# A change to a kernel

A Trainium2 kernel in raw Bass. Each change is traced through the code before it is run; then its result is given, and at the end why.

## The inputs

From the reference program:

~~~python
kernel_name = 'mk_audio_tower_d1_tok_audfeat2048_r4_778e33'
~~~

The reference program's inputs, by name, type and shape:

~~~text
x: float32 [64, 125, 64]
L0_tok_W: float32 [1024, 512]
L0_tok_b: float32 [512]
L0_tok_g1: float32 [1024]
L0_tok_b1: float32 [1024]
L0_tok_g2: float32 [512]
L0_tok_b2: float32 [512]
L0_attn_w_gate: float32 [2816, 512]
L0_attn_g_gate: float32 [512]
L0_attn_w_down: float32 [512, 1408]
L0_attn_g_down: float32 [1408]
L0_ffn_router_w: float32 [32, 512]
L0_ffn_w_gate: float32 [32, 512, 192]
L0_ffn_w_up: float32 [32, 512, 192]
L0_ffn_w_down: float32 [32, 192, 512]
~~~

## The kernel

This version passes the check below. Parts that the changes do not touch are left out, as marked.

~~~python
import concourse.bass as bass
from concourse import mybir
from contextlib import ExitStack
F32 = mybir.dt.float32
F32R = mybir.dt.float32r
BF16 = mybir.dt.bfloat16
F16 = mybir.dt.float16
I32 = mybir.dt.int32
ALU = mybir.AluOpType
ACT = mybir.ActivationFunctionType
AX = mybir.AxisListType
NB, NPATCH, TIN, FEAT = 64, 7, 16, 64
TOK = NB * NPATCH
NG, G = 4, TOK // 4
KIN = TIN * FEAT
KC = KIN // 128
D = 512
DC = D // 128
I1 = 1408
IC = I1 // 128
NE, TOPK, IE = 32, 8, 192
# ... lines 22 to 26 left out
WG = 2 * 4 * IE
# ... lines 28 to 31 left out
EPS6, EPS5 = 1e-6, 1e-5
N_ROOTS = 6 * NG
# ... lines 34 to 37 left out
def pieces(g):
    runs = []
    t = g * G
    while t < (g + 1) * G:
        size = min(NB - t % NB, (g + 1) * G - t)
        runs.append((t - g * G, t // NB, t % NB, size))
        t += size
# ... lines 45 to 64 left out
def program(nc, x, w_tok, b_tok, g1, b1, g2, b2, w_in, g_in, w_down, g_down, w_router, we_gate, we_up, we_down, out):
# ... lines 66 to 68 left out
    with ctx:
        def sb(name, shape, dt):
            return ctx.enter_context(nc.sbuf_tensor(name, shape, dt))
        def sem(name):
            return ctx.enter_context(nc.semaphore(name))
# ... lines 74 to 76 left out
        def late(cols, dt=F32):
            at[0] += cols
            return big[:, at[0] - cols:at[0]].bitcast(dt) if dt != F32 else big[:, at[0] - cols:at[0]]
        rows = late(NG * ROW)[0:G, :].rearrange("p (g r) -> p g r", g=NG)
        q2 = late(I1 // 2, BF16)[0:G, :]
        got = late(2 * ROW).rearrange("p (s r) -> p s r", s=2)
        xr_t = late(DC * G).rearrange("p (c t) -> p c t", c=DC)
# ... lines 84 to 88 left out
        swi = late(2 * I1)[0:G, :].rearrange("p (s i) -> p s i", s=2)
        swg = late(2 * I1)[0:G, :].rearrange("p (s i) -> p s i", s=2)
# ... lines 91 to 98 left out
        w_t = sb("w_t", [128, DC * 2 * I1], BF16)
        w_t4 = w_t[:, :].rearrange("p (c o) -> p c o", c=DC)
# ... lines 101 to 104 left out
        wtok_h = whl_flat[:, 0:KC * D].rearrange("p (c n) -> p c n", c=KC)
        wtok_l = whl_flat[:, KC * D:2 * KC * D].rearrange("p (c n) -> p c n", c=KC)
        yh = sb("yh", [P, 2, D], F32R)
        yl = sb("yl", [P, 2, D], F32R)
        patch_parts = [(whl_flat[:, 2 * KC * D:2 * KC * D + KC * G], whl_flat[:, 2 * KC * D + KC * G:2 * KC * D + 2 * KC * G]),
                       (yh[:, :, :].rearrange("p s d -> p (s d)")[:, 0:KC * G],
                        yl[:, :, :].rearrange("p s d -> p (s d)")[:, 0:KC * G])]
        patch_h = [high.rearrange("p (b t) -> p b t", b=2) for high, _ in patch_parts]
        patch_l = [low.rearrange("p (b t) -> p b t", b=2) for _, low in patch_parts]
        raw = sb("raw", [128, 2, WCOLS], F32)
        raw_flat = raw[:, :, :].rearrange("p s c -> p (s c)")
        wtok_raw = raw_flat[:, 0:KC * D].rearrange("p (c n) -> p c n", c=KC)
        q2_t = raw_flat[:, WCOLS:WCOLS + IC * TOK // 2].bitcast(BF16).rearrange("p (c t) -> p c t", c=IC)
        w_down_last = sb("w_down_last", [128, I1], F32)
        w_down_raw = [raw_flat[:, m * I1:(m + 1) * I1] for m in range(DC - 1)] + [w_down_last[:, :]]
        h = sb("h", [G, NG, D], F32)
        h_work = sb("h_work", [G, D], F32)
        q1_t = sb("q1_t", [128, DC, TOK], BF16)
        q1 = sb("q1", [G, 2, D], BF16)
        bias_bc = sb("bias_bc", [G, D], F32)
        g2_bc = sb("g2_bc", [G, D], F32)
        b2_bc = sb("b2_bc", [G, D], F32)
        gin_bc = sb("gin_bc", [G, D], F32)
        gdn_bc = sb("gdn_bc", [G, I1], F32)
        g1_c = sb("g1_c", [128, KC], F32)
        b1_c = sb("b1_c", [128, KC], F32)
        stats = sb("stats", [G, 2, 6], F32)
        mv = sb("mv", [G, 2], F32)
        ssq = sb("ssq", [G, 8], F32)
        amax = sb("amax", [G, 8], F32)
        qscale = sb("qscale", [G, 1], F32)
# ... lines 136 to 142 stand in the diff
        wmean = sb("wmean", [128, 2], F32)
        wscale = sb("wscale", [128, 2], F32)
        ident = sb("ident", [128, 128], F32)
        ident16 = sb("ident16", [128, 128], BF16)
        ones = sb("ones", [128, 128], F32)
        minus_half = sb("minus_half", [G, 1], F32)
        root_in = sb("root_in", [G, N_ROOTS], F32)
        root_out = sb("root_out", [G, N_ROOTS], F32)
        before = sb("before", [G, NG, TOK], BF16)
        rw_raw = sb("rw_raw", [NE, D], F32)
        rw_t = sb("rw_t", [128, DC, NE], F32)
# ... lines 154 to 166 left out
        count = sb("count", [NE, 1], F32)
# ... lines 168 to 193 left out
        hl = sb("hl", [IH, 2, P], F32R)
        sel = sb("sel", [P, 2, TOK], F32R)
        ps = ctx.enter_context(nc.psum_tensor("ps", [128, 8, 512], F32))
        def bank(b, n=1):
            return ps[:, b:b + n, :].rearrange("p b c -> p (b c)")
        def levels_of(w):
            return w.bitcast(BF16)[:, 0::2]
        def patch_bank(g):
            b = (0, 6)[g % 2]
            return ps[:, b:b + 2, 0:4 * G]
# ... lines 204 to 209 stand in the diff
        ld_gu = [sem(f"ld_gu{n}") for n in range(2)]
        ld_dn = [sem(f"ld_dn{n}") for n in range(2)]
        ld_pa = [sem(f"ld_pa{n}") for n in range(2)]
        ld_ps = [sem(f"ld_ps{n}") for n in range(2)]
        ld_got = [sem(f"ld_got{n}") for n in range(2)]
        dve_chain = sem("dve_chain")
        pool_chain = sem("pool_chain")
        root_ready = sem("root_ready")
        root_done = sem("root_done")
        act_chain = sem("act_chain")
# ... lines 220 to 224 left out
        wtok_h_ready = sem("wtok_h_ready")
        wtok_l_ready = sem("wtok_l_ready")
        tok_done = sem("tok_done")
        tok_read = sem("tok_read")
        bias_done = sem("bias_done")
        bias_read = sem("bias_read")
        norm_ready = sem("norm_ready")
        affine_ready = sem("affine_ready")
        q1_ready = sem("q1_ready")
        q1t_done = sem("q1t_done")
# ... lines 235 to 242 stand in the diff
        scales_ready = sem("scales_ready")
        gate_done = sem("gate_done")
        value_done = sem("value_done")
        sig_ready = sem("sig_ready")
        gate_read = sem("gate_read")
        swi_ready = sem("swi_ready")
        ssq2_ready = sem("ssq2_ready")
        swg_ready = sem("swg_ready")
        fscale_ready = sem("fscale_ready")
        scaled_ready = sem("scaled_ready")
        q2_ready = sem("q2_ready")
# ... lines 254 to 258 left out
        rw_done = sem("rw_done")
        rw_ready = sem("rw_ready")
# ... lines 261 to 314 left out
        def _(sp):
            for g in range(NG):
                for p, n, b, size in pieces(g):
                    sp.dma_start(xt[p:p + size, g, :],
                                 x[b:b + size, n * TIN:(n + 1) * TIN, :].rearrange("b t f -> b (t f)")
                                 ).then_inc(ld_x[g], 16)
                if g < 2:
                    sp.dma_start(raw_flat[:, g * 4 * D:(g + 1) * 4 * D],
                                 w_tok.rearrange("(p c) n -> p (c n)", c=KC)[:, g * 4 * D:(g + 1) * 4 * D]
                                 ).then_inc(ld_wtok[g], 16)
            for dst, src, n in ((bias_bc, b_tok, D), (g2_bc, g2, D), (b2_bc, b2, D), (gin_bc, g_in, D)):
                sp.dma_start(dst[:, :], bcast(src, n)).then_inc(ld_vec, 16)
# ... lines 327 to 329 left out
            sp.dma_start(gdn_bc[:, :], bcast(g_down, I1)).then_inc(ld_late, 16)
            sp.dma_start(rw_raw[:, :], w_router).then_inc(ld_late, 16)
            sp.wait_ge(wtok_l_ready, 2)
            sp.wait_ge(bias_done, 1)
            for m in range(DC):
                sp.dma_start(w_down_raw[m], wdown_v[:, m, :]).then_inc(ld_wdown[m], 16)
# ... lines 336 to 372 left out
            for g in range(NG):
                sp.wait_ge(fin_ready, g + 1)
                for p, n, b, size in pieces(g):
                    sp.dma_start(out[b:b + size, n, :], fin[p:p + size, g, :]).then_inc(out_done, 16)
            sp.wait_ge(out_done, 16 * sum(len(pieces(g)) for g in range(NG)))
        @block.gpsimd
        def _(pool):
            chain = [0]
            def link(ins):
                chain[0] += 1
                ins.then_inc(pool_chain, 1)
                pool.wait_ge(pool_chain, chain[0])
            link(nc.gpsimd.memset(ones[:, :], 1.0))
            link(nc.gpsimd.memset(ident[:, :], 0.0))
            link(nc.gpsimd.affine_select(out=ident[:, :], in_=ident[:, :], compare_op=ALU.not_equal, fill=1.0,
                                         base=0, pattern=[[-1, 128]], channel_multiplier=1))
            link(nc.gpsimd.tensor_copy(ident16[:, :], ident[:, :]))
            link(nc.gpsimd.memset(minus_half[:, :], -0.5))
# ... lines 391 to 396 stand in the diff
            link(nc.gpsimd.memset(before_e[:, :], 1.0))
            nc.gpsimd.affine_select(out=before_e[:, :], in_=before_e[:, :], compare_op=ALU.is_gt, fill=0.0,
                                    base=0, pattern=[[1, NE]], channel_multiplier=-1).then_inc(consts, 1)
            nc.gpsimd.memset(ones16[:, :], 1.0).then_inc(consts, 1)
            for t, pattern, mult in ((iota_e, [[0, 1]], 1), (iota_e16, [[0, 1]], 1), (iota_t, [[1, NT]], 0),
                                     (trow, [[1, TOK]], 0), (iota_p, [[0, 1]], 1)):
                nc.gpsimd.iota(t[:, :], pattern=pattern, base=0, channel_multiplier=mult,
                               allow_small_or_imprecise_dtypes=True).then_inc(consts, 1)
# ... lines 405 to 432 stand in the diff
                root(2)
                affine(g)
            root()
            down_gain(0)
            root()
            down_gain(1)
            root()
            for g in range(2, NG):
                down_gain(g)
                root(2)
            root(2)
# ... lines 444 to 447 left out
            def split_low(st, d):
                s = st.slot(d)
                wait(pool, guh_ready, st.upto(d))
                for n in range(2):
                    cols = slice(n * WG // 2, (n + 1) * WG // 2)
                    last = nc.gpsimd.tensor_tensor(whl[:, s, 1, cols], raw[:, s, cols],
                                                   whl[:, s, 0, cols].bitcast(F32), ALU.subtract)
# ... lines 455 to 467 left out
            for st in steps(pool, half):
                if st.last:
                    continue
                split_low(st, 2)
                wait(pool, idx_ready, st.upto(3))
                wait(pool, xt_done, st.upto(1))
                wait(pool, gate_col, st.upto(1))
                pool.sem_inc(gather_go, 1)
                if st.first:
                    gather(first_idx, 3, 1)
                else:
# ... lines 479 to 490 stand in the diff
            def patch_high(g):
                act.wait_ge(t1_done, g + 1)
                if g >= 2:
                    act.wait_ge(tok_done, g - 1)
                nc.scalar.activation(patch_h[g % 2], patch_bank(g), ACT.Copy).then_inc(ph_ready, 1)
            scrapped = []
            def scrap(sem_, count):
                if scrapped:
                    act.wait_ge(*scrapped.pop())
                scrapped.append((sem_, count))
            def abs_in(n):
                act.wait_ge(ld_win[n // 2], 16)
# ... lines 503 to 509 stand in the diff
                                     bank(4)[:, 0:DC * G // 2].bitcast(BF16).rearrange("p (c t) -> p c t", c=DC),
                                     ACT.Copy).then_inc(q1t_ready, 1)
            def sign_w(n):
                act.wait_ge(wt_done, n + 1)
                src = bank(6 + n % 2).bitcast(BF16)
                if n < 11:
                    dst = w_t4[:, :, 2 * n * 128:(2 * n + 2) * 128].rearrange("p c (b q) -> p b c q", b=2)
                    src = src.rearrange("p (b c q) -> p b c q", b=2, c=DC)
                else:
                    c0 = 2 * (n - 11)
                    w = min(2, IC - c0)
                    dst = wd_t[:, c0:c0 + w, :].rearrange("p c d -> p (c d)")
                    src = src[:, 0:w * D]
                nc.scalar.activation(dst, src, ACT.Sign, bias=minus_one[:, 0:1]).then_inc(wt_ready, 1)
            split_tok_high(0)
            split_tok_high(1)
            patch_high(0)
            patch_high(1)
            abs_in(0)
            abs_in(1)
            patch_high(2)
            abs_in(2)
            abs_in(3)
            patch_high(3)
# ... lines 534 to 550 stand in the diff
                act.wait_ge(gate_done, g + 1)
                if g >= 2:
                    act.wait_ge(swg_ready, g - 1)
                nc.scalar.activation(swi[:, g % 2, :], bank(0, 3)[0:G, 0:I1], ACT.Sigmoid, scale=deq[:, g:g + 1]
                                     ).then_inc(sig_ready, 1)
            def square2(g):
                act.wait_ge(swi_ready, g + 1)
                scrap(ssq2_ready, g + 1)
                nc.scalar.activation(junk[0:G, 0:I1], swi[:, g % 2, :], ACT.Square, accum_out=ssq[:, 4 + g:5 + g]
                                     ).then_inc(ssq2_ready, 1)
            def scale2(g):
                act.wait_ge(fscale_ready, g + 1)
                nc.scalar.activation(swg[:, g % 2, :], swg[:, g % 2, :], ACT.Identity, scale=fscale[:, g:g + 1],
                                     bias=magic[0:G, 0:1]).then_inc(scaled_ready, 1)
            def copy_q2t(g):
# ... lines 566 to 568 left out
                for (a, b), src in ((Q2T_A, bank(6)), (Q2T_B, bank(7))):
                    last = nc.scalar.activation(q2_t[:, a:b, g * G:(g + 1) * G],
                                                src[:, 0:(b - a) * G // 2].bitcast(BF16).rearrange("p (c t) -> p c t", t=G),
                                                ACT.Copy)
                last.then_inc(q2t_ready, 1)
            def copy_xrt(g):
                act.wait_ge(xrt_done, g + 1)
                if g:
                    act.wait_ge(logit_done, g)
                nc.scalar.activation(xr_t[:, :, :], bank(7)[:, 0:DC * G].rearrange("p (c t) -> p c t", c=DC), ACT.Copy
# ... lines 579 to 589 stand in the diff
                    square2(g + 1)
                scale2(g)
                if g + 2 < NG:
                    sigmoid(g + 2)
                if g:
                    copy_xrt(g - 1)
                copy_q2t(g)
            copy_xrt(3)
            for g in range(NG):
                act.wait_ge(max_ready, g + 1)
                nc.scalar.activation(expo[:, g, :], logits[:, g, :], ACT.Exp, bias=neg_max[:, g:g + 1],
                                     accum_out=esum[:, g:g + 1]).then_inc(exp_ready, 1)
            def gu_high(st, d):
                s = st.slot(d)
                act.wait_ge(ld_gu[s], 2 * st.dma(d))
                nc.scalar.activation(whl[:, s, 0, 0:WG], raw[:, s, 0:WG], ACT.Copy).then_inc(guh_ready, 1)
            def down_high(st, d):
                s = st.slot(d)
                act.wait_ge(ld_dn[s], st.dma(d))
                nc.scalar.activation(whl[0:IH, s, 0, WG:WCOLS], raw[0:IH, s, WG:WCOLS], ACT.Copy).then_inc(dnh_ready, 1)
            def x_high(st, d):
                act.wait_ge(xt_done, st.upto(d))
                nc.scalar.activation(xh[:, :, :], bank(6).rearrange("p (c t) -> p c t", c=4), ACT.Copy
# ... lines 613 to 619 left out
            for st in steps(act, half):
                if not st.last:
# ... lines 622 to 625 left out
                    nc.scalar.activation(hh[:, :, :], bank(5)[0:IH, 0:2 * P].rearrange("p (c t) -> p c t", c=2), ACT.Copy
                                         ).then_inc(hh_ready, 1)
                if not st.first and not (st.last and st.u == 1):
# ... lines 629 to 631 left out
                    nc.scalar.activation(yh[:, s, :], bank(7), ACT.Copy, scale=gate[:, s:s + 1]).then_inc(yh_ready, 1)
# ... lines 633 to 636 left out
        def _(pe):
# ... lines 638 to 640 left out
                return nc.tensor.matmul(dst, al, bh, start=False, stop=stop)
            def transpose_patch(g):
                pe.wait_ge(xhat_ready, g + 1)
                if g >= 2:
                    pe.wait_ge(pl_ready, g - 1)
                dst = patch_bank(g)
                for c in range(KC):
                    last = nc.tensor.transpose(dst[:, c // 4, (c % 4) * G:(c % 4 + 1) * G], xt[:, g, c::KC],
                                               ident[0:G, 0:G])
                last.then_inc(t1_done, 1)
# ... lines 651 to 657 stand in the diff
                last.then_inc(bias_done, 1)
            def tok_product(g):
                acc = bank(2 + g % 2)[0:G, :]
                pe.wait_ge(pl_ready, g + 1)
                if g == 0:
                    pe.wait_ge(wtok_l_ready, 2)
                if g >= 2:
                    pe.wait_ge(tok_read, g - 1)
                for c in range(KC):
                    cols = slice((c % 4) * G, (c % 4 + 1) * G)
                    last = three(acc, patch_h[g % 2][:, c // 4, cols], patch_l[g % 2][:, c // 4, cols],
                                 wtok_h[:, c, :], wtok_l[:, c, :], c == 0, c == KC - 1)
                last.then_inc(tok_done, 1)
            def transpose_q1(g):
                pe.wait_ge(q1_ready, g + 1)
                if g:
                    pe.wait_ge(q1t_ready, g)
                for c in range(DC):
# ... lines 676 to 685 stand in the diff
                    pe.wait_ge(wt_ready, n - 1)
                dst = bank(6 + n % 2).bitcast(BF16)
                if n < 11:
                    pairs = [(levels_of(w_in_raw[:, 2 * n + b, c * 128:(c + 1) * 128]), b * DC + c)
                             for b in range(2) for c in range(DC)]
                else:
                    c0 = 2 * (n - 11)
                    pairs = [(levels_of(w_down_raw[m][:, (c0 + c) * 128:(c0 + c + 1) * 128]), c * DC + m)
                             for c in range(min(2, IC - c0)) for m in range(DC)]
                for src, b in pairs:
                    last = nc.tensor.transpose(dst[:, b * 128:(b + 1) * 128], src, ident16[:, :])
                last.then_inc(wt_done, 1)
# ... lines 698 to 710 stand in the diff
                for a in range(0, I1, 512):
                    w = min(512, I1 - a)
                    for c in range(DC):
                        last = nc.tensor.matmul(bank(3 * half_, 3)[0:G, a:a + w], q1_t[:, c, g * G:(g + 1) * G],
                                                w_t4[:, c, half_ * I1 + a:half_ * I1 + a + w],
                                                start=c == 0, stop=c == DC - 1)
                return last
            def transpose_q2(g):
                pe.wait_ge(q2_ready, g + 1)
                if g:
# ... lines 721 to 736 left out
            def transpose_row(g):
                pe.wait_ge(row_ready, g + 1)
                for c in range(DC):
# ... lines 740 to 742 left out
            def logits_product(g):
# ... lines 744 to 748 left out
                for c in range(DC):
                    last = nc.tensor.matmul(bank(6)[0:G, 0:NE], xr_t[:, c, :], rw_t[:, c, :], start=c == 0, stop=c == DC - 1)
                last.then_inc(logit_done, 1)
            pe.wait_ge(consts, 1)
            transpose_patch(0)
            transpose_patch(1)
            beta_product()
            tok_product(0)
            transpose_patch(2)
            tok_product(1)
            transpose_patch(3)
            tok_product(2)
# ... lines 761 to 781 stand in the diff
            for c in range(DC):
# ... lines 783 to 788 stand in the diff
            for g in range(NG):
                if g + 2 < NG:
                    gate_product(g + 2)
                    value_product(g + 2)
                if g:
                    transpose_row(g - 1)
                transpose_q2(g)
                if g:
                    logits_product(g - 1)
                mlp_out(g)
# ... lines 799 to 813 left out
            nc.tensor.matmul(bank(4)[0:1, 1:2], n_over[:, :], ones[0:NE, 0:1], start=True, stop=True
# ... lines 815 to 876 left out
        def _(dve):
            chain = [0]
            def link(ins):
                chain[0] += 1
                ins.then_inc(dve_chain, 1)
                dve.wait_ge(dve_chain, chain[0])
# ... lines 883 to 890 left out
            def ask_power(src, scale, eps):
                n = powers[0]
                powers[0] += 1
                nc.vector.tensor_scalar(root_in[:, n:n + 1], src, scale, eps, ALU.mult, ALU.add).then_inc(root_ready, 1)
                return n
            def get_power(n):
                dve.wait_ge(root_done, n + 1)
                return root_out[:, n:n + 1]
            def norm_patch(g):
# ... lines 900 to 902 left out
                nc.vector.tensor_scalar(xt[:, g, :], xt[:, g, :], mv[:, 0:1], rstd[:, 0:1], ALU.subtract, ALU.mult
                                        ).then_inc(xhat_ready, 1)
            def patch_low(g):
                dve.wait_ge(ph_ready, g + 1)
                nc.vector.tensor_tensor(patch_l[g % 2], patch_bank(g), patch_h[g % 2].bitcast(F32), ALU.subtract
                                        ).then_inc(pl_ready, 1)
            def quant_scale(which, g, norm):
                n = 4 * which + g
                link(nc.vector.tensor_scalar(amax[:, n:n + 1], amax[:, n:n + 1], norm[:, 0:1], EPS5, ALU.mult, ALU.max))
                link(nc.vector.reciprocal(qscale[:, :], amax[:, n:n + 1]))
# ... lines 913 to 918 stand in the diff
                last.then_inc(wtok_l_ready, 1)
            def full_bias():
                dve.wait_ge(bias_done, 1)
                nc.vector.tensor_tensor(bias_bc[:, :], bank(4)[0:G, :], bias_bc[:, :], ALU.add).then_inc(bias_read, 1)
                dve.wait_ge(bias_read, 1)
            def token_norm(g):
                dve.wait_ge(tok_done, g + 1)
                nc.vector.tensor_tensor(h[:, g, :], bank(2 + g % 2)[0:G, :], bias_bc[:, :], ALU.add).then_inc(tok_read, 1)
                dve.wait_ge(tok_read, g + 1)
                moments(h[:, g, :], D)
                rstd = power(mv[:, 1:2], 1.0, EPS6)
                nc.vector.tensor_scalar(h[:, g, :], h[:, g, :], mv[:, 0:1], rstd[:, 0:1], ALU.subtract, ALU.mult
                                        ).then_inc(norm_ready, 1)
            def quantise1(g):
                dve.wait_ge(affine_ready, g + 1)
                moments(h[:, g, :], D)
                n = ask_power(mv[:, 1:2], 1.0 + EPS6, EPS5 * EPS6)
                link(nc.vector.scalar_tensor_tensor(h_work[:, :], h[:, g, :], mv[:, 0:1], gin_bc[:, :],
                                                    ALU.subtract, ALU.mult))
                link(nc.vector.tensor_reduce(amax[:, g:g + 1], h_work[:, :], AX.X, ALU.max, apply_absolute_value=True))
                link(quant_scale(0, g, get_power(n)))
                link(nc.vector.tensor_scalar(h_work[:, :], h_work[:, :], fscale[:, g:g + 1], MAGIC, ALU.mult, ALU.add))
                if g >= 2:
# ... lines 942 to 955 stand in the diff
                nc.vector.tensor_scalar(w, w, wscale[:, which:which + 1], LEVEL_MAGIC, ALU.mult, ALU.add
                                        ).then_inc(level_ready, 1)
            dve.wait_ge(consts, 1)
# ... lines 959 to 986 stand in the diff
                dve.wait_ge(sig_ready, g + 1)
                nc.vector.tensor_tensor(v, bank(0, 3)[0:G, 0:I1], v, ALU.mult).then_inc(gate_read, 1)
                dve.wait_ge(value_done, g + 1)
                dve.wait_ge(gate_read, g + 1)
                nc.vector.scalar_tensor_tensor(v, bank(3, 3)[0:G, 0:I1], deq_sq[:, g:g + 1], v, ALU.mult, ALU.mult
                                               ).then_inc(swi_ready, 1)
            def factor2(g):
                n = 4 + g
                dve.wait_ge(ssq2_ready, g + 1)
                p = ask_power(ssq[:, n:n + 1], 1.0 / I1, EPS6)
                dve.wait_ge(swg_ready, g + 1)
                link(nc.vector.tensor_reduce(amax[:, n:n + 1], swg[:, g % 2, :], AX.X, ALU.max, apply_absolute_value=True))
                quant_scale(1, g, get_power(p)).then_inc(fscale_ready, 1)
            def quantise2(g):
# ... lines 1001 to 1003 left out
                nc.vector.tensor_scalar(q2[:, :], swg[:, g % 2, :], -MAGIC, 127.0, ALU.add, ALU.min).then_inc(q2_ready, 1)
            def residual(g):
                dve.wait_ge(z_done, g + 1)
                link(nc.vector.tensor_scalar(deq2[:, :], amax[:, 4 + g:5 + g], 1.0 / 127.0, wmean[0:G, 1:2],
                                             ALU.mult, ALU.mult))
                nc.vector.scalar_tensor_tensor(h[:, g, :], bank(7)[0:G, :], deq2[:, 0:1], h[:, g, :], ALU.mult, ALU.add
# ... lines 1010 to 1012 left out
                rstd = power(mv[:, 1:2], 1.0, EPS5)
                nc.vector.tensor_scalar(rows[:, g, 0:D], h[:, g, :], mv[:, 0:1], rstd[:, 0:1], ALU.subtract, ALU.mult
                                        ).then_inc(row_ready, 1)
            def top(g):
# ... lines 1017 to 1021 left out
                nc.vector.tensor_scalar(neg_max[:, g:g + 1], top8[:, 0:1], -1.0, None, ALU.mult).then_inc(max_ready, 1)
# ... lines 1023 to 1037 left out
            def picked_weights():
                dve.wait_ge(exp_ready, NG)
                dve.wait_ge(mask_ready, NG)
                link(nc.vector.reciprocal(esum[:, :], esum[:, :]))
                for g in range(NG):
                    last = nc.vector.scalar_tensor_tensor(picked[:, g, :], expo[:, g, :], esum[:, g:g + 1], mask[:, g, :],
                                                          ALU.mult, ALU.mult, accum_out=psum8[:, g:g + 1])
                link(last)
                link(nc.vector.reciprocal(psum8[:, :], psum8[:, :]))
                for g in range(NG):
                    last = nc.vector.tensor_scalar(rows[:, g, D:ROW], picked[:, g, :], psum8[:, g:g + 1], None, ALU.mult)
# ... lines 1049 to 1053 left out
            link(nc.vector.tensor_tensor(count[:, :], mask_t[:, TOK - 1:TOK], rank[:, TOK - 1:TOK], ALU.add))
            link(nc.vector.tensor_scalar(mask_t[:, :], mask_t[:, :], FAR, -FAR, ALU.mult, ALU.add))
            link(nc.vector.tensor_tensor(place[:, :], mask_t[:, :], rank, ALU.add))
            link(nc.vector.tensor_scalar(n_over[:, :], count[:, :], float(P), None, ALU.is_gt))
            link(nc.vector.scalar_tensor_tensor(n_over[:, :], count[:, :], 2.0 * P, n_over[:, :], ALU.is_gt, ALU.add))
            nc.vector.scalar_tensor_tensor(n_over[:, :], count[:, :], 3.0 * P, n_over[:, :], ALU.is_gt, ALU.add
                                           ).then_inc(place16_ready, 1)
            for t in range(4):
                dve.wait_ge(first_place_done, t + 1)
                nc.vector.scalar_tensor_tensor(hit[:, :], bank(t)[:, 0:TOK], iota_p[:, 0:1], trow[:, :], ALU.is_equal, ALU.mult,
                                               accum_out=first_f[:, t:t + 1]).then_inc(hit_ready, 1)
# ... lines 1065 to 1067 left out
            link(nc.vector.tensor_scalar(start[:, :], bank(4)[0:NE, 0:1], float(NE), None, ALU.add))
            link(nc.vector.tensor_scalar(halff[:, :], bank(4)[0:1, 1:2], 0.5, 0.25, ALU.mult, ALU.add))
            link(nc.vector.tensor_scalar(halff[:, :], halff[:, :], MAGIC, -MAGIC, ALU.add, ALU.add))
# ... lines 1071 to 1073 left out
            link(nc.vector.scalar_tensor_tensor(t_b[:, :], t_a[:, :], n_over[:, 0:1], t_b[:, :], ALU.is_lt, ALU.mult))
            link(nc.vector.tensor_scalar(t_c[:, :], iota_t[:, :], iota_e[:, 0:1], None, ALU.is_equal))
            link(nc.vector.tensor_tensor(t_c[:, :], t_c[:, :], t_b[:, :], ALU.add))
            link(nc.vector.tensor_copy(owner[:, :], t_c[:, :]))
            link(nc.vector.scalar_tensor_tensor(t_b[:, :], t_a[:, :], 1.0, t_b[:, :], ALU.add, ALU.mult))
            link(nc.vector.tensor_scalar(t_b[:, :], t_b[:, :], -float(P), None, ALU.mult))
            nc.vector.scalar_tensor_tensor(shift[:, :], t_c[:, :], FAR, t_b[:, :], ALU.mult, ALU.add
                                           ).then_inc(owner_ready, 1)
            dve.wait_ge(tables_done, 1)
            link(nc.vector.tensor_scalar(shift_c[:, :], bank(4)[0:NT, 2:3], -FAR, None, ALU.add))
            nc.vector.tensor_scalar(place_tile[:, :], bank(5)[0:NT, 0:TOK], shift_c[:, 0:1], None, ALU.add
                                    ).then_inc(place_ready, 1)
            nc.vector.tensor_copy(owner_row[:, :], bank(4)[0:1, 8:8 + NT]).then_inc(table_ready, 1)
            def find(st, d):
                s = st.slot(d)
                dve.wait_ge(ld_pa[s], st.dma(d - 4))
                nc.vector.scalar_tensor_tensor(hit[:, :], place_a[:, s, :], iota_p[:, 0:1], trow[:, :], ALU.is_equal, ALU.mult,
                                               accum_out=idx_f[:, s:s + 1]).then_inc(hit_ready, 1)
# ... lines 1092 to 1114 left out
            for st in steps(dve, half):
                if not st.last:
                    dve.wait_ge(silu_ready, st.upto(0))
                    nc.vector.tensor_tensor(hid[:, :], bank(4)[:, IE:2 * IE], sg[:, :], ALU.mult).then_inc(hid_ready, 1)
# ... lines 1119 to 1122 left out
                if not st.first and not (st.last and st.u == 1):
                    s = st.slot(-1)
                    dve.wait_ge(yh_ready, st.upto(-1))
                    nc.vector.scalar_tensor_tensor(yl[:, s, :], bank(7), gate[:, s:s + 1], yh[:, s, :].bitcast(F32),
                                                   ALU.mult, ALU.subtract).then_inc(yl_ready, 1)
# ... lines 1128 to 1136 left out
            for g in range(NG):
                nc.vector.tensor_tensor(fin[:, g, :], bank(g)[0:G, :], h[:, g, :], ALU.add).then_inc(fin_ready, 1)
# ... lines 1139 to 1155 left out
~~~

## The check

Each version is built for the chip and then run in the instruction-level simulator with its race detector on. The run must end, and the outputs must be finite and agree with the reference within bounds. A version can fail by a data race, a semaphore race, a deadlock, NaN or inf, wrong values, a read of memory that it has not written, or a refusal by the build. The simulator fills memory that was never written with NaN and refuses most reads of bytes that still belong to an earlier tile. The race detector takes semaphore waits and drains, with what follows from them, as order. Queue order serves between TensorE's matmuls and transposes, except in the row-tile case below; on another engine it does not order a compute instruction's write after an earlier compute instruction's read, whatever the distance. It also counts as data races, when nothing orders them, two engines on one PSUM bank and 32-partition quadrant, reads included; two matmuls from different row tiles of one tiling mode into one bank and quadrant; and two Pool instructions in which different Q7 cores both read or both write the same 16 partitions, the cores being counted from each operand's start partition. A wait on an engine's compute instruction covers its earlier compute instructions. Most reads of SBUF or PSUM bytes last written under another tensor's name are refused, padding included.

## Change 1, to the kernel above

~~~diff
--- before.py
+++ after.py
@@ -136,7 +136,7 @@
         deq = sb("deq", [G, NG], F32)
         deq_sq = sb("deq_sq", [G, NG], F32)
         deq2 = sb("deq2", [G, 1], F32)
-        abs_sum = sb("abs_sum", [128, 2, 8], F32)
+        abs_sum = sb("abs_sum", [128, 8 + DC], F32)
         abs_tot = sb("abs_tot", [128, 2], F32)
         zeros16 = sb("zeros16", [128, D], BF16)
         junk = sb("junk", [128, 3 * D], BF16)
@@ -204,6 +204,7 @@
         ld_x = [sem(f"ld_x{g}") for g in range(NG)]
         ld_wtok = [sem(f"ld_wtok{n}") for n in range(2)]
         ld_vec = sem("ld_vec")
+        ld_patch = sem("ld_patch")
         ld_late = sem("ld_late")
         ld_win = [sem(f"ld_win{n}") for n in range(4)]
         ld_wdown = [sem(f"ld_wdown{n}") for n in range(DC)]
@@ -235,8 +236,8 @@
         q1t_ready = sem("q1t_ready")
         abs_in_ready = sem("abs_in_ready")
         abs_down_ready = sem("abs_down_ready")
-        tot_in = sem("tot_in")
         tot_done = sem("tot_done")
+        tot_read = sem("tot_read")
         level_ready = sem("level_ready")
         wt_done = sem("wt_done")
         wt_ready = sem("wt_ready")
@@ -391,6 +392,28 @@
             nc.gpsimd.memset(minus_one[:, :], -1.0)
             nc.gpsimd.memset(magic[:, :], MAGIC)
             nc.gpsimd.memset(zeros16[:, :], 0.0).then_inc(consts, 1)
+            roots = [0]
+            def root(count=1):
+                for _ in range(count):
+                    n = roots[0]
+                    roots[0] += 1
+                    pool.wait_ge(root_ready, n + 1)
+                    nc.gpsimd.tensor_tensor(root_out[:, n:n + 1], root_in[:, n:n + 1], minus_half[:, :], ALU.pow
+                                            ).then_inc(root_done, 1)
+            def affine(g):
+                if g == 0:
+                    pool.wait_ge(ld_vec, 16 * 4)
+                pool.wait_ge(norm_ready, g + 1)
+                link(nc.gpsimd.tensor_tensor(h[:, g, :], h[:, g, :], g2_bc[:, :], ALU.mult))
+                nc.gpsimd.tensor_tensor(h[:, g, :], h[:, g, :], b2_bc[:, :], ALU.add).then_inc(affine_ready, 1)
+            def down_gain(g):
+                if g == 0:
+                    pool.wait_ge(ld_late, 32)
+                pool.wait_ge(swi_ready, g + 1)
+                if g >= 2:
+                    pool.wait_ge(q2_ready, g - 1)
+                nc.gpsimd.tensor_tensor(swg[:, g % 2, :], swi[:, g % 2, :], gdn_bc[:, :], ALU.mult).then_inc(swg_ready, 1)
+            root(2)
             link(nc.gpsimd.memset(before[:, :, :], 1.0))
             nc.gpsimd.affine_select(out=before[:, :, :], in_=before[:, :, :], compare_op=ALU.is_gt, fill=0.0,
                                     base=0, pattern=[[-G, NG], [1, TOK]], channel_multiplier=-1).then_inc(consts, 1)
@@ -405,28 +428,7 @@
             link(nc.gpsimd.memset(first_pick[:, :, :], 1.0))
             nc.gpsimd.affine_select(out=first_pick[:, :, :], in_=first_pick[:, :, :], compare_op=ALU.is_equal, fill=0.0,
                                     base=0, pattern=[[-1, 4], [0, 128]], channel_multiplier=1).then_inc(consts, 1)
-            roots = [0]
-            def root(count=1):
-                for _ in range(count):
-                    n = roots[0]
-                    roots[0] += 1
-                    pool.wait_ge(root_ready, n + 1)
-                    nc.gpsimd.tensor_tensor(root_out[:, n:n + 1], root_in[:, n:n + 1], minus_half[:, :], ALU.pow
-                                            ).then_inc(root_done, 1)
-            def affine(g):
-                if g == 0:
-                    pool.wait_ge(ld_vec, 16 * 6)
-                pool.wait_ge(norm_ready, g + 1)
-                link(nc.gpsimd.tensor_tensor(h[:, g, :], h[:, g, :], g2_bc[:, :], ALU.mult))
-                nc.gpsimd.tensor_tensor(h[:, g, :], h[:, g, :], b2_bc[:, :], ALU.add).then_inc(affine_ready, 1)
-            def down_gain(g):
-                if g == 0:
-                    pool.wait_ge(ld_late, 32)
-                pool.wait_ge(swi_ready, g + 1)
-                if g >= 2:
-                    pool.wait_ge(q2_ready, g - 1)
-                nc.gpsimd.tensor_tensor(swg[:, g % 2, :], swi[:, g % 2, :], gdn_bc[:, :], ALU.mult).then_inc(swg_ready, 1)
-            root(NG)
+            root(2)
             root()
             affine(0)
             for g in range(1, NG):
@@ -479,12 +481,12 @@
                     gather(idx, st.slot(3), st.slot(3))
         @block.scalar
         def _(act):
-            act.dma_start(g1_c[:, :], g1.rearrange("(p c) -> p c", c=KC)).then_inc(ld_vec, 16)
-            act.dma_start(b1_c[:, :], b1.rearrange("(p c) -> p c", c=KC)).then_inc(ld_vec, 16)
+            act.dma_start(g1_c[:, :], g1.rearrange("(p c) -> p c", c=KC)).then_inc(ld_patch, 16)
+            act.dma_start(b1_c[:, :], b1.rearrange("(p c) -> p c", c=KC)).then_inc(ld_patch, 16)
             def split_tok_high(n):
                 act.wait_ge(ld_wtok[n], 16)
                 if n == 0:
-                    act.wait_ge(ld_vec, 16 * 6)
+                    act.wait_ge(ld_patch, 32)
                 for c in range(4 * n, 4 * n + 4):
                     last = nc.scalar.activation(wtok_h[:, c, :], wtok_raw[:, c, :], ACT.Copy, scale=g1_c[:, c:c + 1])
                 last.then_inc(wtok_h_ready, 1)
@@ -503,7 +505,7 @@
                 a, b = ABS_PART[n], ABS_PART[n + 1]
                 scrap(abs_in_ready, n + 1)
                 nc.scalar.activation(junk[:, 0:(b - a) * D], w_in_raw[:, a:b, :].rearrange("p b d -> p (b d)"), ACT.Abs,
-                                     accum_out=abs_sum[:, 0, n:n + 1]).then_inc(abs_in_ready, 1)
+                                     accum_out=abs_sum[:, n:n + 1]).then_inc(abs_in_ready, 1)
             def copy_q1t(g):
                 act.wait_ge(q1t_done, g + 1)
                 nc.scalar.activation(q1_t[:, :, g * G:(g + 1) * G],
@@ -534,17 +536,18 @@
             for n in range(4, 8):
                 abs_in(n)
             copy_q1t(0)
-            copy_q1t(1)
             for m in range(DC):
                 act.wait_ge(ld_wdown[m], 16)
                 scrap(abs_down_ready, m + 1)
-                nc.scalar.activation(junk[:, 0:I1], w_down_raw[m], ACT.Abs, accum_out=abs_sum[:, 1, m:m + 1]
+                nc.scalar.activation(junk[:, 0:I1], w_down_raw[m], ACT.Abs, accum_out=abs_sum[:, 8 + m:9 + m]
                                      ).then_inc(abs_down_ready, 1)
-            for n in range(6):
+            copy_q1t(1)
+            for n in range(17):
                 sign_w(n)
+            act.wait_ge(rw_done, 1)
+            nc.scalar.activation(rw_t[:, :, :], bank(6)[:, 0:DC * NE].rearrange("p (c e) -> p c e", c=DC), ACT.Copy
+                                 ).then_inc(rw_ready, 1)
             copy_q1t(2)
-            for n in range(6, 11):
-                sign_w(n)
             copy_q1t(3)
             act.wait_ge(scales_ready, 1)
             def sigmoid(g):
@@ -579,11 +582,6 @@
                                      ).then_inc(xrt_ready, 1)
             sigmoid(0)
             square2(0)
-            for n in range(11, 17):
-                sign_w(n)
-            act.wait_ge(rw_done, 1)
-            nc.scalar.activation(rw_t[:, :, :], bank(6)[:, 0:DC * NE].rearrange("p (c e) -> p c e", c=DC), ACT.Copy
-                                 ).then_inc(rw_ready, 1)
             sigmoid(1)
             for g in range(NG):
                 if g + 1 < NG:
@@ -651,7 +649,7 @@
             def beta_product():
                 pe.wait_ge(ld_wtok[0], 16)
                 pe.wait_ge(ld_wtok[1], 16)
-                pe.wait_ge(ld_vec, 16 * 6)
+                pe.wait_ge(ld_patch, 32)
                 for c in range(KC):
                     last = nc.tensor.matmul(bank(4)[0:G, :], b1_c[:, c:c + 1].broadcast_to([128, G]), wtok_raw[:, c, :],
                                             start=c == 0, stop=c == KC - 1)
@@ -676,10 +674,10 @@
                     last = nc.tensor.transpose(bank(4)[:, c * G // 2:(c + 1) * G // 2].bitcast(BF16),
                                                q1[:, g % 2, c * 128:(c + 1) * 128], ident16[0:G, 0:G])
                 last.then_inc(q1t_done, 1)
-            def total(which):
-                n = 8 if which == 0 else DC
-                nc.tensor.matmul(bank(5)[:, 8 * which:8 * which + n], ones[:, :], abs_sum[:, which, 0:n],
-                                 start=True, stop=True).then_inc(tot_done, 1)
+            def totals():
+                pe.wait_ge(abs_in_ready, 8)
+                pe.wait_ge(abs_down_ready, DC)
+                nc.tensor.matmul(bank(5)[:, 0:8 + DC], ones[:, :], abs_sum[:, :], start=True, stop=True).then_inc(tot_done, 1)
             def transpose_w(n):
                 pe.wait_ge(level_ready, n + 1 if n < 11 else 11 + DC)
                 if n >= 2:
@@ -698,13 +696,15 @@
             def gate_product(g):
                 if g == 0:
                     pe.wait_ge(wt_ready, 11)
-                    pe.wait_ge(q1t_ready, NG)
-                    pe.wait_ge(tot_in, 2)
                 else:
                     pe.wait_ge(gate_read, g)
+                pe.wait_ge(q1t_ready, g + 1)
                 products(g, 0).then_inc(gate_done, 1)
             def value_product(g):
-                if g:
+                if g == 0:
+                    pe.wait_ge(q1t_ready, NG)
+                    pe.wait_ge(tot_read, 1)
+                else:
                     pe.wait_ge(swi_ready, g)
                 products(g, 1).then_inc(value_done, 1)
             def products(g, half_):
@@ -761,21 +761,9 @@
             tok_product(3)
             pe.wait_ge(bias_read, 1)
             transpose_q1(0)
+            totals()
             transpose_q1(1)
-            pe.wait_ge(abs_in_ready, 8)
-            total(0)
-            for n in range(6):
-                transpose_w(n)
-            transpose_q1(2)
-            for n in range(6, 11):
-                transpose_w(n)
-            pe.wait_ge(tot_in, 1)
-            pe.wait_ge(abs_down_ready, DC)
-            total(1)
-            transpose_q1(3)
-            gate_product(0)
-            value_product(0)
-            for n in range(11, 17):
+            for n in range(17):
                 transpose_w(n)
             pe.wait_ge(ld_late, 32)
             pe.wait_ge(wt_ready, 17)
@@ -783,6 +771,10 @@
                 last = nc.tensor.transpose(bank(6)[:, c * NE:(c + 1) * NE], rw_raw[:, c * 128:(c + 1) * 128],
                                            ident[0:NE, 0:NE])
             last.then_inc(rw_done, 1)
+            transpose_q1(2)
+            gate_product(0)
+            transpose_q1(3)
+            value_product(0)
             gate_product(1)
             value_product(1)
             pe.wait_ge(rw_ready, 1)
@@ -913,6 +905,7 @@
                 return nc.vector.tensor_scalar(fscale[:, g:g + 1], qscale[:, :], 127.0, norm[:, 0:1], ALU.mult, ALU.mult)
             def tok_low(n):
                 dve.wait_ge(wtok_h_ready, n + 1)
+                dve.wait_ge(ld_patch, 32)
                 for c in range(4 * n, 4 * n + 4):
                     last = nc.vector.scalar_tensor_tensor(wtok_l[:, c, :], wtok_raw[:, c, :], g1_c[:, c:c + 1],
                                                           wtok_h[:, c, :].bitcast(F32), ALU.mult, ALU.subtract)
@@ -942,14 +935,14 @@
                     dve.wait_ge(q1t_done, g - 1)
                 nc.vector.tensor_scalar(q1[:, g % 2, :], h_work[:, :], -MAGIC, 127.0, ALU.add, ALU.min
                                         ).then_inc(q1_ready, 1)
-            def weight_scale(which, n, size):
-                dve.wait_ge(tot_done, which + 1)
-                dve_ins = nc.vector.tensor_reduce(abs_tot[:, which:which + 1], bank(5)[:, 8 * which:8 * which + n], AX.X, ALU.add)
-                dve_ins.then_inc(tot_in, 1)
-                dve.wait_ge(tot_in, which + 1)
-                link(nc.vector.tensor_scalar(wmean[:, which:which + 1], abs_tot[:, which:which + 1], 1.0 / size, EPS5,
-                                             ALU.mult, ALU.max))
-                link(nc.vector.reciprocal(wscale[:, which:which + 1], wmean[:, which:which + 1]))
+            def weight_scales():
+                dve.wait_ge(tot_done, 1)
+                for which, cols, size in ((0, slice(0, 8), 2 * I1 * D), (1, slice(8, 8 + DC), I1 * D)):
+                    link(nc.vector.tensor_reduce(abs_tot[:, which:which + 1], bank(5)[:, cols], AX.X, ALU.add))
+                    link(nc.vector.tensor_scalar(wmean[:, which:which + 1], abs_tot[:, which:which + 1], 1.0 / size, EPS5,
+                                                 ALU.mult, ALU.max))
+                nc.vector.reciprocal(wscale[:, :], wmean[:, :]).then_inc(tot_read, 1)
+                dve.wait_ge(tot_read, 1)
             def levels(n):
                 which = 0 if n < 11 else 1
                 w = w_in_raw[:, 2 * n:2 * n + 2, :] if n < 11 else w_down_raw[n - 11]
@@ -959,28 +952,26 @@
             norm_patch(0)
             norm_patch(1)
             tok_low(0)
+            tok_low(1)
             patch_low(0)
-            tok_low(1)
+            patch_low(1)
             norm_patch(2)
-            patch_low(1)
             norm_patch(3)
-            dve.wait_ge(ld_vec, 16 * 6)
+            dve.wait_ge(ld_vec, 16 * 4)
             full_bias()
             patch_low(2)
             token_norm(0)
             patch_low(3)
             for g in range(1, NG):
                 token_norm(g)
+                if g == 3:
+                    weight_scales()
+                    for n in range(11 + DC):
+                        levels(n)
                 quantise1(g - 1)
-            weight_scale(0, 8, 2 * I1 * D)
-            for n in range(11):
-                levels(n)
-            weight_scale(1, DC, I1 * D)
             quantise1(3)
             link(nc.vector.tensor_scalar(deq[:, 0:NG], amax[:, 0:NG], 1.0 / 127.0, wmean[0:G, 0:1], ALU.mult, ALU.mult))
             nc.vector.tensor_tensor(deq_sq[:, :], deq[:, 0:NG], deq[:, 0:NG], ALU.mult).then_inc(scales_ready, 1)
-            for n in range(11, 11 + DC):
-                levels(n)
             dve.wait_ge(scales_ready, 1)
             def swiglu(g):
                 v = swi[:, g % 2, :]
~~~

### Trace

1. Hunks in order.
   - `abs_sum` goes from [128, 2, 8] to [128, 12].
   - `ld_patch` is added. `tot_in` is replaced by `tot_read`.
   - Pool: the helpers `root`, `affine` and `down_gain` move up. `root(NG)` becomes `root(2)`, more constants, `root(2)`. `affine` waits `ld_vec` 64.
   - ACT: the g1/b1 loads signal `ld_patch`. The accumulator columns are renumbered. `copy_q1t(1)` moves after the down abs sums. All 17 `sign_w` and `rw_t` come before `copy_q1t(2)`, `copy_q1t(3)` and `sigmoid(0)`.
   - PE: `beta_product` waits `ld_patch`. One `totals()` writes bank 5, columns 0:12. The waits of `gate_product` and `value_product` change. All `transpose_w` and the router transpose come before `transpose_q1(2)`.
   - DVE: `tok_low` waits `ld_patch`. `patch_low(1)` comes earlier. `weight_scales()` and all 15 `levels` run inside the loop at g == 3, before `quantise1(2)`.

2. Load counts. SP issues four DMAs on `ld_vec`, for `bias_bc`, `g2_bc`, `b2_bc` and `gin_bc`, so the total is 64. DVE and Pool wait exactly 64. ACT issues two on `ld_patch`, total 32, and ACT, PE and DVE wait 32. Both waits ask for the full total, so no partial set of completions can meet them. `split_tok_high(1)` has no wait of its own for `g1_c`, but it follows `split_tok_high(0)` on ACT, which waited.

3. Can Pool block in the early `root(2)`? It waits `root_ready` 1 and 2, from `norm_patch(0)` and `norm_patch(1)`. DVE needs `consts` 1 before them, and the `zeros16` memset gives that just ahead of `root(2)`. `minus_half` is linked. `norm_patch(2)` and `norm_patch(3)` then wait `root_done` 3 and 4, after Pool's remaining constants, which wait on nothing outside Pool. No cycle forms here.

4. Power order on DVE: patches 0 to 3 take n = 0..3, and `token_norm(0)` takes 4. Then token 1 and quant 0 take 5 and 6, token 2 and quant 1 take 7 and 8, and token 3 and quant 2 take 9 and 10. Quant 3 takes 11. Pool runs 2 + 2 + 1, `affine(0)`, then `root(2)`; `affine(g)` for g = 1..3, then `root()`. With `levels` now between 9 and 10, Pool simply waits at n = 10. `quantise1(2)` needs `affine_ready` 3, given by `affine(2)` before that wait. `affine(3)` follows n = 10, and `quantise1(3)` comes after it.

5. Patch stage. DVE now reaches `patch_low(1)` before `norm_patch(2)`. It waits `ph_ready` 2. ACT gives that after `t1_done` 2, and PE gives that after `xhat_ready` 2. None of these needs `xhat_ready` 3. `tok_product(0)` needs `pl_ready` 1 and `wtok_l_ready` 2, both earlier on DVE. `transpose_patch(3)` needs `pl_ready` 2 and `xhat_ready` 4, both on DVE before `full_bias()`. In `norm_patch`, the reuse of `mv` rests on `moments`, whose body is left out; two `norm_patch` calls still stand adjacent at 0/1, and at 2/3 the same body is used.

6. Does the later total deadlock? PE runs `transpose_q1(0)` (`q1_ready` 1), then waits `abs_in_ready` 8 and `abs_down_ready` 4. ACT finishes abs_in 4..7, then `copy_q1t(0)` waits `q1t_done` 1, already issued ahead of `totals()`. The four down sums wait their loads, which SP issues after `wtok_l_ready` 2 and `bias_done` 1, both early. Only then does `copy_q1t(1)` wait `q1t_done` 2, which PE produces after `totals()`. DVE reaches `tot_done` 1 after `quantise1(1)` and `token_norm(3)`, neither of which needs the total. The order is acyclic.

7. Is every column of `abs_sum` written? `abs_in` writes columns 0..7 and the down sums write 8..11, exactly the 12 that `abs_sum[:, :]` reads. The output is 12 fp32 columns of one bank. DVE reduces columns 0:8 and 8:12. `abs_tot` and `wmean` are linked before use. The reciprocal covers both columns and is waited through `tot_read` before `levels(0)`. The divisors 2·I1·D and I1·D are as before.

8. `levels` overwrites `w_in_raw` and `w_down_raw` in place. The ACT abs reads are covered by PE's two waits and then `tot_done`. The down weights' DMA arrival travels along the same path through ACT's `ld_wdown` waits.

9. Weight transposes. `transpose_w(0)` waits `level_ready` 1, `transpose_w(10)` waits 11 and `wt_ready` 9, and `transpose_w(16)` waits 15 and `wt_ready` 15. Banks 6/7 last held patch 3. DVE's `patch_low(3)` read precedes `levels` on DVE, and ACT's read precedes `ph_ready` 4, which DVE waited. ACT's 17 `sign_w` match PE's 17. The router transposes wait `wt_ready` 17 before writing bank 6, and ACT copies after `rw_done`.

10. `wd_t` is now written before `sigmoid(0)`. Its placement is left out. At `sign_w(11)`, `wt_done` 12 implies `level_ready` 15 and all w_in transposes, hence `token_norm(3)`, `tok_done` 4 and every abs sum. Patch, token-weight and raw w_in data have therefore lost their readers. The remaining q1 work uses `h`, `h_work`, `q1`, `q1_t` and `gin_bc`, each an own `sb` tensor. `swi` is first written after `gate_done` 1, later than all weight transposes.

11. q1 tail. `quantise1(2)` waits `q1t_done` 1 and `quantise1(3)` waits 2, both before `transpose_w(0)` on PE. `transpose_q1(2)` waits `q1_ready` 3 and `q1t_ready` 2, and `copy_q1t(1)` stands before `sign_w`. ACT reaches `copy_q1t(2)` after `rw_done`, which PE has issued first. `transpose_q1(3)` waits `q1t_ready` 3. `copy_q1t(3)` gives 4.

12. Does `gate_product(0)` run too soon? It writes banks 0..2 and needs only q1_t slice 0: `wt_ready` 17 and `q1t_ready` 1 are met, while ACT writes other slices. Bank 2's last reader `token_norm(2)` and the patch reads of banks 0/1 precede `levels`, which PE has waited. DVE and ACT touch no bank 0..2 until `gate_done`.

13. `value_product(0)` writes banks 3, 4 and 5. Bank 3 was read by `token_norm(3)`, before `levels`. Bank 4 is also the q1 staging bank; `q1t_ready` 4 closes its last ACT read. Bank 5 was read by both reductions, and `tot_read` 1 sits on a later DVE instruction, which covers them. The Trainium skill's PSUM page says two engines on one bank and quadrant collide even in disjoint columns, so the order of these reads and this write matters, and the wait gives it.

14. Scales. ACT waits `scales_ready` before `sigmoid(0)`; DVE sets it after `quantise1(3)`, with `amax`, `wmean` and `deq` all linked. `square2(0)` pops (`abs_down_ready`, 4) for `junk`, already met. `gate_product(1)` waits `gate_read` 1, from `swiglu(0)`, whose `value_done` 1 is issued earlier on PE. `value_product(1)` waits `swi_ready` 1. Neither needs anything PE issues later.

15. The riskiest new access is `value_product(0)` overwriting banks 4 and 5 after the interleaved q1 transposes and the joint total. `pe.wait_ge(q1t_ready, NG)` and `pe.wait_ge(tot_read, 1)` close it. The deadlock candidates resolve acyclically, and the operands keep legal engines and shapes. Residual doubt lies in the left-out placement of `wd_t` and in unseen users of the changed semaphores. The forecast is a pass.

Verdict before the run: it passes the check (chance of passing: 88 in 100).

### Result

The version passed the check.

## Why change 1 passed

A near version failed with a data race:

~~~text
PsumBankConflict: PSUM bank conflict (core 0): DVE READ(ps) and the earlier PE WRITE(ps) both use PSUM bank 5, partitions 0-31, and nothing orders them: the earlier instruction is PE instruction #142 and engine DVE is only synchronized with PE instructions through #141.
Prior Instruction I-881 :  PE Matmult wait:S[abs_down_ready]>=4 out=[dt.float32@ps_set+2568:[[4096, 128], [1, 4]]] in=[dt.float32@abs_sum_set+8:[[16, 128], [1, 4]], dt.float32@ones_set:[[128, 128], [1, 128]]] start_tensor_calc=True stop_tensor_calc=True tile_size=(128, 128) tile_position=(0, 0)  update:S[tot_done]++1
[cut]
~~~

From that version to this one (the hunks that bear on the fault; 5 others are left out):

~~~diff
--- before.py
+++ after.py
@@ -675,8 +675,8 @@
                                                q1[:, g % 2, c * 128:(c + 1) * 128], ident16[0:G, 0:G])
                 last.then_inc(q1t_done, 1)
-            def total(which):
-                n = 8 if which == 0 else DC
-                nc.tensor.matmul(bank(5)[:, 8 * which:8 * which + n], ones[:, :], abs_sum[:, which, 0:n],
-                                 start=True, stop=True).then_inc(tot_done, 1)
+            def totals():
+                pe.wait_ge(abs_in_ready, 8)
+                pe.wait_ge(abs_down_ready, DC)
+                nc.tensor.matmul(bank(5)[:, 0:8 + DC], ones[:, :], abs_sum[:, :], start=True, stop=True).then_inc(tot_done, 1)
             def transpose_w(n):
                 pe.wait_ge(level_ready, n + 1 if n < 11 else 11 + DC)
@@ -762,8 +762,5 @@
             pe.wait_ge(bias_read, 1)
             transpose_q1(0)
-            pe.wait_ge(abs_in_ready, 8)
-            total(0)
-            pe.wait_ge(abs_down_ready, DC)
-            total(1)
+            totals()
             transpose_q1(1)
             for n in range(17):
@@ -939,12 +936,12 @@
                 nc.vector.tensor_scalar(q1[:, g % 2, :], h_work[:, :], -MAGIC, 127.0, ALU.add, ALU.min
                                         ).then_inc(q1_ready, 1)
-            def weight_scale(which, n, size):
-                dve.wait_ge(tot_done, which + 1)
-                dve_ins = nc.vector.tensor_reduce(abs_tot[:, which:which + 1], bank(5)[:, 8 * which:8 * which + n], AX.X, ALU.add)
-                dve_ins.then_inc(tot_in, 1)
-                dve.wait_ge(tot_in, which + 1)
-                link(nc.vector.tensor_scalar(wmean[:, which:which + 1], abs_tot[:, which:which + 1], 1.0 / size, EPS5,
-                                             ALU.mult, ALU.max))
-                link(nc.vector.reciprocal(wscale[:, which:which + 1], wmean[:, which:which + 1]))
+            def weight_scales():
+                dve.wait_ge(tot_done, 1)
+                for which, cols, size in ((0, slice(0, 8), 2 * I1 * D), (1, slice(8, 8 + DC), I1 * D)):
+                    link(nc.vector.tensor_reduce(abs_tot[:, which:which + 1], bank(5)[:, cols], AX.X, ALU.add))
+                    link(nc.vector.tensor_scalar(wmean[:, which:which + 1], abs_tot[:, which:which + 1], 1.0 / size, EPS5,
+                                                 ALU.mult, ALU.max))
+                nc.vector.reciprocal(wscale[:, :], wmean[:, :]).then_inc(tot_read, 1)
+                dve.wait_ge(tot_read, 1)
             def levels(n):
                 which = 0 if n < 11 else 1
@@ -969,9 +966,6 @@
                 token_norm(g)
                 if g == 3:
-                    weight_scale(0, 8, 2 * I1 * D)
-                    weight_scale(1, DC, I1 * D)
-                    for n in range(11):
-                        levels(n)
-                    for n in range(11, 11 + DC):
+                    weight_scales()
+                    for n in range(11 + DC):
                         levels(n)
                 quantise1(g - 1)
~~~

The easiest place to break was bank 5, where PE writes the weight totals and DVE reads them. This version writes them with one matmul, `bank(5)[:, 0:8 + DC]`. `dve.wait_ge(tot_done, 1)` therefore puts all of PE's totals before either reduction. `pe.wait_ge(tot_read, 1)` then holds `value_product(0)`, the next writer of bank 5.

The near version issued `total(0)` and `total(1)` with only `pe.wait_ge(abs_down_ready, DC)` between them. The message names the second matmul. Its output at ps+2568 is 5·512 + 8, so it is column 8 of bank 5, four columns wide. The DVE read is likely the reduction in `weight_scale(0, ...)`, which had waited for `tot_done` 1 only, matching "synchronized with PE instructions through #141".

Disjoint columns do not help. The check's text, the message and the Trainium skill's PSUM page all set the conflict by bank and 32-partition quadrant. The page adds that such overlap on the chip raises `PSUM_COLLISION`, with wrong reads possible; that is not run here.

The kernel before the change also had two totals, but `pe.wait_ge(tot_in, 1)` stood before `total(1)`.

The trace in hindsight. The forecast was right. Steps 6, 7 and 13 decided it: the single total has an acyclic order, its 12 columns are all written, and `tot_read` guards the overwrite by `value_product(0)`. Step 13 cites the bank-and-quadrant rule but applies it only to that overwrite. No step says that merging two matmuls into one is what keeps the first reduction clear of a second PE write, the fault of the near version. Step 5, on the reuse of `mv`, and step 10, on the placement of `wd_t`, rested on left-out lines. The pass settles both doubts for the checker, and the doubt about unseen users of the changed semaphores.

To carry over. When several matmuls write columns of one PSUM bank and another engine reads them, check that the reader's wait count covers every matmul already free to issue, or that PE waits for the read before the next one. Disjoint columns give no protection within a bank and quadrant.
